# A change to a kernel

A Trainium2 kernel in Tile for eight cores. Each change is traced through the code before it is run; then its result is given, and at the end why.

## The kernel

This version passes the check below.

~~~python
import numpy as np
import ml_dtypes
import concourse.bass as bass
from concourse import mybir
F32 = mybir.dt.float32
BF16 = mybir.dt.bfloat16
I32 = mybir.dt.int32
OP = mybir.AluOpType
AF = mybir.ActivationFunctionType
X = mybir.AxisListType.X
EPS = 1e-5
D = 128
L = 256
HEADS = 8
HD = 16
def input_shard_spec():
    c8 = ("core_a", "core_b", "hbm")
    c4 = ("core_b", "hbm")
    return {
        "L0_attn_X": (c8, None, None),
        "L0_ffn_w1": (c4, None, None),
        "L0_ffn_b1": (c4, None),
        "L0_ffn_w2": (c4, None, None),
        "L0_ffn_b2": (c4, None),
    }
def _tables():
    half = HD // 2
    pos = np.arange(L, dtype=np.float64)
    base = (np.arange(0, HD, 2, dtype=np.float64) + 0.4 * HD) / (1.4 * HD)
    sc = base[None, :] ** (pos / 512.0)[:, None]
    inv = 1.0 / 10000.0 ** (np.arange(half, dtype=np.float64) / half)
    ang = pos[:, None] * inv[None, :]
    gam = (1.0 - np.exp(np.linspace(np.log(1 / 32), np.log(1 / 64), HEADS))).astype(np.float32)
    lg = np.log(gam.astype(np.float64))
    sgn = np.tile(np.array([-1.0, 1.0]), half)
    dup = lambda t: np.repeat(t, 2, axis=-1)
    out = []
    for s, g in ((sc, 1.0), (1.0 / sc, -1.0)):
        c = dup(np.cos(ang) * s)
        n = dup(np.sin(ang) * s) * sgn[None, :]
        dec = np.exp(g * lg[:, None] * (pos - 128.0)[None, :])
        for t in (c, n):
            full = dec[:, :, None] * t[None, :, :]
            out.append(full.transpose(0, 2, 1).reshape(D, L))
    return np.stack(out, axis=1)
def _constants():
    tab = _tables()
    p = np.arange(128)
    ident = np.eye(128)
    caus = (p[None, :] >= p[:, None]).astype(np.float64)
    blk = (p[None, :] // HD == p[:, None] // HD).astype(np.float64)
    ones32 = np.zeros((128, 8, 32))
    for j in range(8):
        ones32[:, j, 4 * j : 4 * j + 4] = 1.0
    bf = np.concatenate(
        [tab.reshape(128, -1), ident, caus, blk, ones32.reshape(128, -1)], axis=1
    ).astype(ml_dtypes.bfloat16)
    m2 = np.stack([(p // HD) % 2 == 0, (p // HD) % 2 == 1], axis=1)
    m8 = np.stack([(p // 4) % 8 == j for j in range(8)], axis=1)
    f = np.concatenate([m2, m8], axis=1).astype(np.float32)
    return bf, f
def kernel(tc, ins, outs):
    nc = tc.nc
    V, S, P, T = nc.vector, nc.scalar, nc.gpsimd, nc.tensor
    cb_np, cf_np = _constants()
    cb_d = nc.inline_tensor(cb_np, name="kconst_bf")
    cf_d = nc.inline_tensor(cf_np, name="kconst_f32")
    groups = [[0], [1], [2, 3]]
    with (
        tc.sbuf_pool(name="const", bufs=1) as cp,
        tc.sbuf_pool(name="work", bufs=2) as wp,
        tc.sbuf_pool(name="keep", bufs=1) as kp,
        tc.sbuf_pool(name="expp", bufs=4) as ep,
        tc.psum_pool(name="psA", bufs=2) as pa,
        tc.psum_pool(name="psB", bufs=4) as pb,
    ):
        x0 = cp.tile([128, 8, 128], BF16, name="x0")
        xd = ins["L0_attn_X"][:, :, :].rearrange("b (t p) d -> p (b t) d", p=128)
        for g in groups:
            a, b = g[0] * 2, g[-1] * 2 + 2
            nc.sync.dma_start(out=x0[:, a:b, :], in_=xd[:, a:b, :])
        cb = cp.tile([128, cb_np.shape[1]], BF16, name="cb")
        nc.scalar.dma_start(out=cb[:], in_=cb_d[:, :])
        cf = cp.tile([128, cf_np.shape[1]], F32, name="cf")
        nc.scalar.dma_start(out=cf[:], in_=cf_d[:, :])
        tabs = [cb[:, 256 * i : 256 * i + 256] for i in range(4)]
        ident = cb[:, 1024:1152]
        caus = cb[:, 1152:1280]
        blk = cb[:, 1280:1408]
        ones32 = cb[:, 1408:1664].rearrange("p (j c) -> p j c", j=8)
        m2 = cf[:, 0:2]
        m8 = cf[:, 2:10]
        def load(name, src, shape, dt=BF16, eng=None):
            t = cp.tile(shape, dt, name=name)
            (eng or nc.sync).dma_start(out=t[:], in_=src)
            return t
        def colvec(name, src, eng=None):
            raw = load(name + "_r", src.rearrange("l d -> d l"), [128, src.shape[0]], eng=eng)
            return raw
        hw = {}
        for n in ("Wq", "Wk", "Wv"):
            t = cp.tile([128, 2, 128], BF16, name=n)
            for l in range(2):
                nc.gpsimd.dma_start(
                    out=t[:, l, :].rearrange("d (h e) -> d h e", h=HEADS),
                    in_=ins["L0_attn_" + n][l, :, :, :].rearrange("h d e -> d h e"),
                )
            hw[n] = t
        WG = load("WG", ins["L0_attn_W_G"][:, :, :].rearrange("l d e -> d l e"), [128, 2, 128])
        WO = load("WO", ins["L0_attn_W_O"][:, :, :].rearrange("l d e -> d l e"), [128, 2, 128])
        vecs_src = ["gn_w", "gn_b", "ln1_w", "ln1_b", "ln2_w", "ln2_b"]
        vraw = cp.tile([128, 6, 2], BF16, name="vraw")
        for i, n in enumerate(vecs_src):
            nc.scalar.dma_start(out=vraw[:, i, :], in_=ins["L0_attn_" + n][:, :].rearrange("l d -> d l"))
        vf = cp.tile([128, 6, 2], F32, name="vf")
        P.tensor_copy(out=vf[:], in_=vraw[:])
        gnw, gnb, l1w, l1b, l2w, l2b = (
            [vf[:, i, l : l + 1] for l in range(2)] for i in range(6)
        )
        W1 = load("W1", ins["L0_attn_ffn_w1"][:, :, :].rearrange("l d f -> d l f"), [128, 2, 512])
        W2 = load("W2", ins["L0_attn_ffn_w2"][:, :, :].rearrange("l (k p) d -> p l k d", p=128), [128, 2, 4, 128])
        b1r = load("b1r", ins["L0_attn_ffn_b1"][:, :].rearrange("l (k p) -> p l k", p=128), [128, 2, 4])
        b1 = cp.tile([128, 2, 4], F32, name="b1")
        P.tensor_copy(out=b1[:], in_=b1r[:])
        b2 = load("b2", ins["L0_attn_ffn_b2"][:, :].partition_broadcast(128), [128, 2, 128])
        lgr = cp.tile([128, 2], BF16, name="lgr")
        nc.sync.dma_start(out=lgr[:, 0:1], in_=ins["L0_ffn_ln_g"][:].unsqueeze(1))
        nc.sync.dma_start(out=lgr[:, 1:2], in_=ins["L0_ffn_ln_b"][:].unsqueeze(1))
        lg = cp.tile([128, 2], F32, name="lg")
        P.tensor_copy(out=lg[:], in_=lgr[:])
        fw = {n: load(n, ins["L0_ffn_" + n][:, :], [128, 128]) for n in ("wq", "wk", "wv", "wo")}
        E1 = load("E1", ins["L0_ffn_w1"][:, :, :].rearrange("l d f -> d l f"), [128, 2, 512])
        E2 = load("E2", ins["L0_ffn_w2"][:, :, :].rearrange("l (k p) d -> p l k d", p=128), [128, 2, 4, 128])
        e1r = load("e1r", ins["L0_ffn_b1"][:, :].rearrange("l (k p) -> p l k", p=128), [128, 2, 4])
        e1 = cp.tile([128, 2, 4], F32, name="e1")
        P.tensor_copy(out=e1[:], in_=e1r[:])
        e2 = load("e2", ins["L0_ffn_b2"][:, :].partition_broadcast(128), [128, 2, 128])
        hs = {}
        for n in ("Wq", "Wk"):
            t = cp.tile([128, 2, 128], BF16, name=n + "s")
            src = hw[n][:].rearrange("d l (a two) -> d l a two", two=2)
            dst = t[:].rearrange("d l (a two) -> d l a two", two=2)
            for l in range(2):
                P.tensor_copy(out=dst[:, l, :, 0], in_=src[:, l, :, 1])
                P.tensor_copy(out=dst[:, l, :, 1], in_=src[:, l, :, 0])
            hs[n] = t
        WvC = cp.tile([128, 2, 128], BF16, name="WvC")
        vm = cp.tile([128, 16], F32, name="vm")
        for l in range(2):
            V.tensor_reduce(
                out=vm[:, 8 * l : 8 * l + 8],
                in_=hw["Wv"][:, l, :].rearrange("d (h e) -> d h e", h=8), axis=X, op=OP.add,
            )
            V.scalar_tensor_tensor(
                out=WvC[:, l, :].rearrange("d (h e) -> d h e", h=8),
                in0=vm[:, 8 * l : 8 * l + 8].unsqueeze(2).to_broadcast([128, 8, 16]),
                scalar=-1.0 / HD,
                in1=hw["Wv"][:, l, :].rearrange("d (h e) -> d h e", h=8),
                op0=OP.mult, op1=OP.add,
            )
        WOh = cp.tile([128, 2, 128], BF16, name="WOh")
        WOb = cp.tile([128, 2, 128], BF16, name="WOb")
        P.tensor_scalar(out=WOh[:], in0=WO[:], scalar1=0.5, scalar2=1.0, op0=OP.mult, op1=OP.mult)
        for l in range(2):
            P.tensor_scalar(out=WOb[:, l, :], in0=WO[:, l, :], scalar1=gnb[l], scalar2=0.5, op0=OP.mult, op1=OP.mult)
        wqh = cp.tile([128, 128], BF16, name="wqh")
        P.tensor_scalar(out=wqh[:], in0=fw["wq"][:], scalar1=0.5, scalar2=1.0, op0=OP.mult, op1=OP.mult)
        vexp = []
        for gi, g in enumerate(groups):
            t = kp.tile([128, 2 * len(g), 4, 8, 32], BF16, name=f"vexp{gi}")
            P.memset(t[:].rearrange("p a b c d -> p (a b c d)").bitcast(I32), 0)
            vexp.append(t)
        def rsqrt_into(y, v, n, tag, eps=EPS, scale=1.0):
            ve = wp.tile([128, 64], F32, tag="rs_ve", name="rs_ve")[:, 0:n]
            V.tensor_scalar(out=ve, in0=v, scalar1=scale, scalar2=eps, op0=OP.mult, op1=OP.add)
            yi = wp.tile([128, 64], F32, tag="rs_y0", name="rs_y0")[:, 0:n]
            V.tensor_scalar(
                out=yi.bitcast(I32), in0=ve.bitcast(I32), scalar1=-0.5, scalar2=float(0x5F3759DF),
                op0=OP.mult, op1=OP.add,
            )
            for it in range(2):
                a = wp.tile([128, 64], F32, tag="rs_a", name="rs_a")[:, 0:n]
                V.scalar_tensor_tensor(out=a, in0=yi, scalar=-0.5, in1=yi, op0=OP.mult, op1=OP.mult)
                V.tensor_tensor(out=a, in0=a, in1=ve, op=OP.mult)
                yo = y if it == 1 else wp.tile([128, 64], F32, tag="rs_y1", name="rs_y1")[:, 0:n]
                V.scalar_tensor_tensor(out=yo, in0=a, scalar=1.5, in1=yi, op0=OP.add, op1=OP.mult)
                yi = yo
        def ln_stats(src, nt):
            st = wp.tile([128, 4, 6], F32, tag="bst", name="bst")
            mv = wp.tile([128, 4, 2], F32, tag="bmv", name="bmv")
            for t in range(nt):
                V.bn_stats(out=st[:, t, :], in_=src[:, t, :])
                V.bn_aggr(out=mv[:, t, :], in_=st[:, t, :])
            return mv
        def ln_norm(dst, src, mv, r, nt):
            for t in range(nt):
                V.tensor_scalar(
                    out=dst[:, t, :], in0=src[:, t, :], scalar1=mv[:, t, 0:1], scalar2=r[:, t : t + 1],
                    op0=OP.subtract, op1=OP.mult,
                )
        def transp(src, nt):
            ps = pb.tile([128, 512], F32, tag="B", name="psT")
            v = ps[:].bitcast(BF16)[:, 0 : nt * 128]
            for t in range(nt):
                T.transpose(v[:, t * 128 : t * 128 + 128], src[:, t, :], ident)
            return v
        def layernorm_T(src, nt, w, b, tag):
            mv = ln_stats(src, nt)
            r = wp.tile([128, 4], F32, tag="lnr", name="lnr")
            rsqrt_into(r[:, 0:nt], mv[:, 0:nt, 1], nt, tag)
            xn = wp.tile([128, 4, 128], BF16, tag="xn", name="xn")
            ln_norm(xn, src, mv, r, nt)
            ps = transp(xn, nt)
            hT = wp.tile([128, 512], BF16, tag="hT", name="hT")[:, 0 : nt * 128]
            V.tensor_scalar(out=hT, in0=ps, scalar1=w, scalar2=b, op0=OP.mult, op1=OP.add)
            return hT
        def psB():
            return pb.tile([128, 512], F32, tag="B", name="psB")
        def psA():
            return pa.tile([128, 2, 512], F32, tag="A", name="psA")
        def ffn(hT, nt, w1, bias, w2, b2t, resid):
            N = nt * 128
            gt = wp.tile([128, 4, 512], BF16, tag="gelu", name="gelu")
            for hf in range(2):
                ps = psA()
                for k in range(2):
                    T.matmul(ps[:, k, 0:N], lhsT=w1[:, (2 * hf + k) * 128 : (2 * hf + k) * 128 + 128], rhs=hT, start=True, stop=True)
                for k in range(2):
                    kk = 2 * hf + k
                    S.activation(gt[:, kk, 0:N], ps[:, k, 0:N], AF.Gelu, bias=bias[:, kk : kk + 1], scale=1.0)
            ps = psB()
            o = ps[:, 0:N]
            o3 = o.rearrange("p (t d) -> p t d", d=128)
            for i, rr in enumerate(resid):
                T.matmul(o3, lhsT=ident, rhs=rr, start=(i == 0), stop=False, skip_group_check=True)
            T.matmul(o3, lhsT=ident, rhs=b2t.unsqueeze(1).to_broadcast([128, nt, 128]), start=False, stop=False, skip_group_check=True)
            for t in range(nt):
                for k in range(4):
                    T.matmul(
                        o[:, t * 128 : t * 128 + 128], lhsT=gt[:, k, t * 128 : t * 128 + 128], rhs=w2[:, k, :],
                        start=False, stop=(k == 3), skip_group_check=True,
                    )
            return o3
        def retention(l, xin, g, gi):
            nb = len(g)
            nt = 2 * nb
            N = nt * 128
            hT = layernorm_T(xin, nt, l1w[l], l1b[l], "ln1")
            qk = []
            for n, (tcs, tsn) in (("Wq", tabs[0:2]), ("Wk", tabs[2:4])):
                pc, pr = psB(), psB()
                T.matmul(pc[:, 0:N], lhsT=hw[n][:, l, :], rhs=hT, start=True, stop=True)
                T.matmul(pr[:, 0:N], lhsT=hs[n][:, l, :], rhs=hT, start=True, stop=True)
                a = wp.tile([128, 512], BF16, tag="rotA", name="rotA")[:, 0:N]
                b = wp.tile([128, 512], BF16, tag="rotB", name="rotB")[:, 0:N]
                v3 = lambda t: t.rearrange("p (b n) -> p b n", n=L)
                bc = lambda t: t.unsqueeze(1).to_broadcast([128, nb, L])
                V.tensor_tensor(out=v3(a), in0=v3(pc[:, 0:N]), in1=bc(tcs), op=OP.mult)
                V.tensor_tensor(out=v3(b), in0=v3(pr[:, 0:N]), in1=bc(tsn), op=OP.mult)
                q = wp.tile([128, 512], BF16, tag="rot" + n, name="rot" + n)[:, 0:N]
                V.tensor_tensor(out=q, in0=a, in1=b, op=OP.add)
                qk.append(q)
            q, k = qk
            pg = psB()
            T.matmul(pg[:, 0:N], lhsT=WG[:, l, :], rhs=hT, start=True, stop=True)
            th = wp.tile([128, 512], BF16, tag="th", name="th")[:, 0:N]
            S.activation(th, pg[:, 0:N], AF.Tanh, scale=0.5)
            g2 = wp.tile([128, 512], BF16, tag="g2", name="g2")[:, 0:N]
            V.scalar_tensor_tensor(out=g2, in0=th, scalar=1.0, in1=pg[:, 0:N], op0=OP.add, op1=OP.mult)
            pv = psB()
            for t in range(nt):
                T.matmul(pv[:, t * 128 : t * 128 + 128], lhsT=hT[:, t * 128 : t * 128 + 128], rhs=WvC[:, l, :], start=True, stop=True)
            v = wp.tile([128, 4, 128], BF16, tag="v", name="v")
            S.activation(v[:, 0:nt, :], pv[:, 0:N].rearrange("p (t d) -> p t d", d=128), AF.Copy)
            kE = wp.tile([128, 2, 512], BF16, tag="kE", name="kE")
            for i in range(2):
                P.tensor_scalar(out=kE[:, i, 0:N], in0=k, scalar1=m2[:, i : i + 1], scalar2=1.0, op0=OP.mult, op1=OP.mult)
            pk = psB()[:].bitcast(BF16)
            for b in range(nb):
                T.transpose(pk[:, b * 128 : b * 128 + 128], k[:, b * L : b * L + 128], ident)
            kt = wp.tile([128, 2, 128], BF16, tag="kt", name="kt")
            S.activation(kt[:, 0:nb, :], pk[:, 0 : nb * 128].rearrange("p (t d) -> p t d", d=128), AF.Copy)
            pst = psB()
            for b in range(nb):
                T.matmul(pst[:, b * 128 : b * 128 + 128], lhsT=kt[:, b, :], rhs=v[:, 2 * b, :], start=True, stop=True)
            st = wp.tile([128, 2, 128], BF16, tag="st", name="st")
            V.tensor_tensor(
                out=st[:, 0:nb, :], in0=pst[:, 0 : nb * 128].rearrange("p (t d) -> p t d", d=128),
                in1=blk.unsqueeze(1).to_broadcast([128, nb, 128]), op=OP.mult,
            )
            py = psB()
            y4 = py[:, 0:N]
            for b in range(nb):
                pm = []
                for gp in range(2):
                    ps = psA()
                    for c in range(2):
                        for va in range(2):
                            for gg in range(2):
                                r0 = 32 * (2 * gp + gg)
                                tok = b * L + c * 128
                                T.matmul(
                                    ps[:, gg, (2 * c + va) * 128 : (2 * c + va) * 128 + 128],
                                    lhsT=kE[r0 : r0 + 32, va, tok : tok + 128], rhs=q[r0 : r0 + 32, tok : tok + 128],
                                    start=True, stop=True,
                                )
                    m = wp.tile([128, 8, 128], BF16, tag="pm", name="pm", bufs=4)
                    V.tensor_tensor(
                        out=m[:], in0=ps[:].rearrange("p a (c n) -> p (a c) n", n=128),
                        in1=caus.unsqueeze(1).to_broadcast([128, 8, 128]), op=OP.mult,
                    )
                    pm.append(m)
                for c in range(2):
                    t = 2 * b + c
                    if c == 1:
                        T.matmul(y4[:, t * 128 : t * 128 + 128], lhsT=q[:, t * 128 : t * 128 + 128], rhs=st[:, b, :], start=True, stop=False, skip_group_check=True)
                    for h in range(8):
                        m = pm[h // 4]
                        sl = ((h // 2) % 2) * 4 + 2 * c + h % 2
                        T.matmul(
                            y4[:, t * 128 + 16 * h : t * 128 + 16 * h + 16], lhsT=m[:, sl, :], rhs=v[:, t, 16 * h : 16 * h + 16],
                            start=(c == 0), stop=True, skip_group_check=True,
                        )
            sq = wp.tile([128, 512], F32, tag="sq", name="sq")[:, 0:N]
            S.activation(sq, y4, AF.Square)
            ss = wp.tile([128, 32], F32, tag="ss", name="ss")[:, 0 : nt * 8]
            V.tensor_reduce(out=ss, in_=sq.rearrange("p (a e) -> p a e", e=16), axis=X, op=OP.add)
            rg = wp.tile([128, 32], F32, tag="rg", name="rg")[:, 0 : nt * 8]
            rsqrt_into(rg, ss, nt * 8, "gn", scale=1.0 / HD)
            z = wp.tile([128, 4, 128], BF16, tag="z", name="z")
            V.tensor_tensor(
                out=z[:, 0:nt, :].rearrange("p t (h e) -> p (t h) e", e=16),
                in0=y4.rearrange("p (a e) -> p a e", e=16), in1=rg.unsqueeze(2).to_broadcast([128, nt * 8, 16]), op=OP.mult,
            )
            pz = transp(z, nt)
            u = wp.tile([128, 512], BF16, tag="u", name="u")[:, 0:N]
            V.scalar_tensor_tensor(out=u, in0=pz, scalar=gnw[l], in1=g2, op0=OP.mult, op1=OP.mult)
            po = psB()
            o3 = po[:, 0:N].rearrange("p (t d) -> p t d", d=128)
            T.matmul(o3, lhsT=ident, rhs=xin[:, 0:nt, :], start=True, stop=False, skip_group_check=True)
            for t in range(nt):
                s = slice(t * 128, t * 128 + 128)
                T.matmul(po[:, s], lhsT=g2[:, s], rhs=WOb[:, l, :], start=False, stop=False, skip_group_check=True)
                T.matmul(po[:, s], lhsT=u[:, s], rhs=WOh[:, l, :], start=False, stop=True, skip_group_check=True)
            x1 = wp.tile([128, 4, 128], BF16, tag="x1", name="x1")
            S.activation(x1[:, 0:nt, :], o3, AF.Copy)
            h2 = layernorm_T(x1, nt, l2w[l], l2b[l], "ln2")
            resid = [x1[:, 0:nt, :]]
            if l == 1:
                a = g[0] * 2
                resid.append(x0[:, a : a + nt, :])
            return ffn(h2, nt, W1[:, l, :], b1[:, l, :], W2[:, l, :, :], b2[:, l, :], resid)
        def softmax_attn(z3, g, gi):
            nb = len(g)
            nt = 2 * nb
            N = nt * 128
            mv = ln_stats(z3, nt)
            r1 = wp.tile([128, 4], F32, tag="lnr", name="lnr")
            rsqrt_into(r1[:, 0:nt], mv[:, 0:nt, 1], nt, "m1")
            xm = kp.tile([128, nt, 128], BF16, name=f"xm{gi}")
            ln_norm(xm, z3, mv, r1, nt)
            v2 = wp.tile([128, 4], F32, tag="v2", name="v2")
            V.tensor_tensor(out=v2[:, 0:nt], in0=r1[:, 0:nt], in1=r1[:, 0:nt], op=OP.mult)
            V.tensor_tensor(out=v2[:, 0:nt], in0=v2[:, 0:nt], in1=mv[:, 0:nt, 1], op=OP.mult)
            r2 = wp.tile([128, 4], F32, tag="lnr2", name="lnr2")
            rsqrt_into(r2[:, 0:nt], v2[:, 0:nt], nt, "m2")
            xn = wp.tile([128, 4, 128], BF16, tag="xn", name="xn")
            for t in range(nt):
                V.tensor_scalar(out=xn[:, t, :], in0=xm[:, t, :], scalar1=r2[:, t : t + 1], scalar2=None, op0=OP.mult)
            ps = transp(xn, nt)
            xT = wp.tile([128, 512], BF16, tag="hT", name="hT")[:, 0:N]
            V.tensor_scalar(out=xT, in0=ps, scalar1=lg[:, 0:1], scalar2=lg[:, 1:2], op0=OP.mult, op1=OP.add)
            pq = psB()
            T.matmul(pq[:, 0:N], lhsT=wqh[:], rhs=xT, start=True, stop=True)
            q = kp.tile([128, N], BF16, name=f"q{gi}")
            V.tensor_copy(out=q[:], in_=pq[:, 0:N])
            pk = psB()
            T.matmul(pk[:, 0:N], lhsT=fw["wk"][:], rhs=xT, start=True, stop=True)
            k = kp.tile([128, N], BF16, name=f"k{gi}")
            V.tensor_copy(out=k[:], in_=pk[:, 0:N])
            kx = kp.tile([128, 8, N], BF16, name=f"kx{gi}")
            for j in range(8):
                eng = V if j % 2 == 0 else P
                eng.tensor_scalar(out=kx[:, j, :], in0=k[:], scalar1=m8[:, j : j + 1], scalar2=1.0, op0=OP.mult, op1=OP.mult)
            pv = psB()
            for t in range(nt):
                T.matmul(pv[:, t * 128 : t * 128 + 128], lhsT=xT[:, t * 128 : t * 128 + 128], rhs=fw["wv"][:], start=True, stop=True)
            for t in range(nt):
                dst = vexp[gi][:, t, :, :, :].rearrange("p c j d -> p c (j d)")
                dst = bass.AP(dst.tensor, dst.offset, [list(dst.ap[0]), [256, 4], [36, 8], [1, 4]])
                V.tensor_copy(out=dst, in_=pv[:, t * 128 : t * 128 + 128].rearrange("p (c j d) -> p c j d", c=4, j=8))
            oT = kp.tile([128, N], BF16, name=f"oT{gi}")
            for b in range(nb):
                acc = psB()
                qs = slice(b * L, b * L + L)
                for j in range(8):
                    pts = []
                    for rp in range(2):
                        ps = psA()
                        for kb in range(2):
                            for rr in range(2):
                                r0 = 32 * (2 * rp + rr)
                                T.matmul(
                                    ps[:, rr, kb * L : kb * L + L],
                                    lhsT=kx[r0 : r0 + 32, j, b * L + kb * 128 : b * L + kb * 128 + 128],
                                    rhs=q[r0 : r0 + 32, qs], start=True, stop=True,
                                )
                        pt = ep.tile([128, 2, 512], BF16, tag="pt", name="pt")
                        S.activation(pt[:], ps[:], AF.Exp)
                        pts.append(pt)
                    for kb in range(2):
                        for r in range(4):
                            rhs = pts[r // 2][:, r % 2, kb * L : kb * L + L]
                            first = j == 0 and kb == 0
                            last = j == 7 and kb == 1
                            T.matmul(
                                acc[32 * r : 32 * r + 32, 0:L], lhsT=vexp[gi][:, 2 * b + kb, r, j, :], rhs=rhs,
                                start=first, stop=last, skip_group_check=True, tile_position=(0, 32 * r),
                            )
                        for r in range(4):
                            rhs = pts[r // 2][:, r % 2, kb * L : kb * L + L]
                            T.matmul(
                                acc[32 * r : 32 * r + 32, L : 2 * L], lhsT=ones32[:, j, :], rhs=rhs,
                                start=False, stop=last, skip_group_check=True, tile_position=(0, 32 * r),
                            )
                rc = wp.tile([128, 256], F32, tag="rc", name="rc")
                V.reciprocal(out=rc[:], in_=acc[:, L : 2 * L])
                V.tensor_tensor(out=oT[:, qs], in0=acc[:, 0:L], in1=rc[:], op=OP.mult)
            return xm, oT
        def moe(xm, oT, g, gi):
            nb = len(g)
            nt = 2 * nb
            N = nt * 128
            e = g[0] // 2
            ps = psB()
            T.matmul(ps[:, 0:N], lhsT=fw["wo"][:], rhs=oT[:], start=True, stop=False, skip_group_check=True)
            for t in range(nt):
                T.matmul(ps[:, t * 128 : t * 128 + 128], lhsT=xm[:, t, :], rhs=ident, start=False, stop=True, skip_group_check=True)
            xf = wp.tile([128, 512], BF16, tag="xf", name="xf")[:, 0:N]
            V.tensor_copy(out=xf, in_=ps[:, 0:N])
            z3 = ffn(xf, nt, E1[:, e, :], e1[:, e, :], E2[:, e, :, :], e2[:, e, :], [xm[:, :, :]])
            mv = ln_stats(z3, nt)
            r = wp.tile([128, 4], F32, tag="lnr", name="lnr")
            rsqrt_into(r[:, 0:nt], mv[:, 0:nt, 1], nt, "f")
            y = kp.tile([128, nt, 128], BF16, name=f"y{gi}")
            ln_norm(y, z3, mv, r, nt)
            return y
        od = outs[0][:, :, :].rearrange("(r b) (t p) d -> p r (b t) d", r=8, p=128)
        zs = []
        for gi, g in enumerate(groups):
            nt = 2 * len(g)
            a = g[0] * 2
            o3 = retention(0, x0[:, a : a + nt, :], g, gi)
            x2 = wp.tile([128, 4, 128], BF16, tag="x2", name="x2")
            S.activation(x2[:, 0:nt, :], o3, AF.Copy)
            o3 = retention(1, x2, g, gi)
            xm, oT = softmax_attn(o3, g, gi)
            zs.append((xm, oT))
        for gi, g in enumerate(groups):
            nt = 2 * len(g)
            y = moe(zs[gi][0], zs[gi][1], g, gi)
            ev = kp.tile([128, 8, nt * 128], BF16, name=f"ev{gi}")
            with tc.collective(replica_groups=[list(range(8))], shared_outs=[ev[:]], sems=1) as cc:
                (recv,) = cc.sems
                inc = cc.remote_dma_broadcast_einops(
                    ev[:], y[:].rearrange("p t d -> p (t d)"), remote_sem=recv, repeat="R p f -> S p R f"
                )
                cc.wait_inc(recv, inc, acquire=[ev[:]])
            a = g[0] * 2
            for t in range(nt):
                (nc.sync if t % 2 == 0 else nc.scalar).dma_start(
                    out=od[:, :, a + t, :], in_=ev[:, :, t * 128 : t * 128 + 128]
                )
~~~

## The check

Each version is built for the chip and then run in the instruction-level simulator with its race detector on. The run must end, and the outputs must be finite and agree with the reference within bounds. A version can fail by a data race, a semaphore race, a deadlock, NaN or inf, wrong values, a read of memory that it has not written, or a refusal by the build. The simulator fills memory that was never written with NaN and refuses most reads of bytes that still belong to an earlier tile. Tile gives a tile its slot at its first write; tiles of one tag take their slots in the order in which the code first writes them, while other ready work may be reordered; a deadlock over slots is found when the kernel is built. The race detector takes semaphore waits and drains, with what follows from them, as order. Queue order serves between TensorE's matmuls and transposes, except in the row-tile case below; on another engine it does not order a compute instruction's write after an earlier compute instruction's read, whatever the distance. It also counts as data races, when nothing orders them, two engines on one PSUM bank and 32-partition quadrant, reads included; two matmuls from different row tiles of one tiling mode into one bank and quadrant; and two Pool instructions in which different Q7 cores both read or both write the same 16 partitions, the cores being counted from each operand's start partition. A wait on an engine's compute instruction covers its earlier compute instructions. Most reads of SBUF or PSUM bytes last written under another tensor's name are refused, padding included.

## Change 1, to the kernel above

~~~diff
--- before.py
+++ after.py
@@ -49,11 +49,8 @@
     ident = np.eye(128)
     caus = (p[None, :] >= p[:, None]).astype(np.float64)
     blk = (p[None, :] // HD == p[:, None] // HD).astype(np.float64)
-    ones32 = np.zeros((128, 8, 32))
-    for j in range(8):
-        ones32[:, j, 4 * j : 4 * j + 4] = 1.0
     bf = np.concatenate(
-        [tab.reshape(128, -1), ident, caus, blk, ones32.reshape(128, -1)], axis=1
+        [ident, tab.reshape(128, -1), caus, blk], axis=1
     ).astype(ml_dtypes.bfloat16)
     m2 = np.stack([(p // HD) % 2 == 0, (p // HD) % 2 == 1], axis=1)
     m8 = np.stack([(p // 4) % 8 == j for j in range(8)], axis=1)
@@ -68,108 +65,104 @@
     groups = [[0], [1], [2, 3]]
     with (
         tc.sbuf_pool(name="const", bufs=1) as cp,
-        tc.sbuf_pool(name="work", bufs=2) as wp,
+        tc.sbuf_pool(name="work", bufs=3) as wp,
         tc.sbuf_pool(name="keep", bufs=1) as kp,
         tc.sbuf_pool(name="expp", bufs=4) as ep,
         tc.psum_pool(name="psA", bufs=2) as pa,
-        tc.psum_pool(name="psB", bufs=4) as pb,
+        tc.psum_pool(name="psB", bufs=3) as pb,
+        tc.psum_pool(name="psC", bufs=1) as pc,
     ):
         x0 = cp.tile([128, 8, 128], BF16, name="x0")
         xd = ins["L0_attn_X"][:, :, :].rearrange("b (t p) d -> p (b t) d", p=128)
-        for g in groups:
-            a, b = g[0] * 2, g[-1] * 2 + 2
-            nc.sync.dma_start(out=x0[:, a:b, :], in_=xd[:, a:b, :])
         cb = cp.tile([128, cb_np.shape[1]], BF16, name="cb")
-        nc.scalar.dma_start(out=cb[:], in_=cb_d[:, :])
         cf = cp.tile([128, cf_np.shape[1]], F32, name="cf")
-        nc.scalar.dma_start(out=cf[:], in_=cf_d[:, :])
-        tabs = [cb[:, 256 * i : 256 * i + 256] for i in range(4)]
-        ident = cb[:, 1024:1152]
+        ident = cb[:, 0:128]
+        tabs = [cb[:, 128 + 256 * i : 384 + 256 * i] for i in range(4)]
         caus = cb[:, 1152:1280]
         blk = cb[:, 1280:1408]
-        ones32 = cb[:, 1408:1664].rearrange("p (j c) -> p j c", j=8)
         m2 = cf[:, 0:2]
         m8 = cf[:, 2:10]
         def load(name, src, shape, dt=BF16, eng=None):
             t = cp.tile(shape, dt, name=name)
             (eng or nc.sync).dma_start(out=t[:], in_=src)
             return t
-        def colvec(name, src, eng=None):
-            raw = load(name + "_r", src.rearrange("l d -> d l"), [128, src.shape[0]], eng=eng)
-            return raw
-        hw = {}
-        for n in ("Wq", "Wk", "Wv"):
-            t = cp.tile([128, 2, 128], BF16, name=n)
-            for l in range(2):
-                nc.gpsimd.dma_start(
-                    out=t[:, l, :].rearrange("d (h e) -> d h e", h=HEADS),
-                    in_=ins["L0_attn_" + n][l, :, :, :].rearrange("h d e -> d h e"),
-                )
-            hw[n] = t
-        WG = load("WG", ins["L0_attn_W_G"][:, :, :].rearrange("l d e -> d l e"), [128, 2, 128])
+        def loadx(g, eng):
+            a, b = g[0] * 2, g[-1] * 2 + 2
+            eng.dma_start(out=x0[:, a:b, :], in_=xd[:, a:b, :])
+        hw = {n: cp.tile([128, 2, 128], BF16, name=n) for n in ("Wq", "Wk", "Wv")}
+        def loadw(n, l, eng):
+            eng.dma_start(
+                out=hw[n][:, l, :].rearrange("d (h e) -> d h e", h=HEADS),
+                in_=ins["L0_attn_" + n][l, :, :, :].rearrange("h d e -> d h e"),
+            )
+        vs = cp.tile([30, 128], BF16, name="vs")
+        loadx(groups[0], nc.sync)
+        nc.scalar.dma_start(out=cb[:, 0:128], in_=cb_d[:, 0:128])
+        nc.scalar.dma_start(out=vs[0:2, :], in_=ins["L0_attn_ln1_w"][:, :])
+        nc.scalar.dma_start(out=vs[2:4, :], in_=ins["L0_attn_ln1_b"][:, :])
+        loadw("Wq", 0, nc.sync)
+        loadw("Wk", 0, nc.sync)
+        nc.scalar.dma_start(out=vs[4:6, :], in_=ins["L0_attn_gn_w"][:, :])
+        nc.scalar.dma_start(out=vs[6:8, :], in_=ins["L0_attn_gn_b"][:, :])
+        nc.sync.dma_start(out=vs[8:10, :], in_=ins["L0_attn_ln2_w"][:, :])
+        nc.sync.dma_start(out=vs[10:12, :], in_=ins["L0_attn_ln2_b"][:, :])
+        nc.scalar.dma_start(out=vs[12:20, :], in_=ins["L0_attn_ffn_b1"][:, :].rearrange("l (k p) -> (l k) p", p=128))
+        nc.sync.dma_start(out=vs[20:28, :], in_=ins["L0_ffn_b1"][:, :].rearrange("l (k p) -> (l k) p", p=128))
+        nc.sync.dma_start(out=vs[28:29, :], in_=ins["L0_ffn_ln_g"][:].unsqueeze(0))
+        nc.sync.dma_start(out=vs[29:30, :], in_=ins["L0_ffn_ln_b"][:].unsqueeze(0))
+        nc.scalar.dma_start(out=cb[:, 128:1408], in_=cb_d[:, 128:1408])
+        loadw("Wv", 0, nc.sync)
+        WG = load("WG", ins["L0_attn_W_G"][:, :, :].rearrange("l d e -> d l e"), [128, 2, 128], eng=nc.scalar)
+        nc.sync.dma_start(out=cf[:], in_=cf_d[:, :])
         WO = load("WO", ins["L0_attn_W_O"][:, :, :].rearrange("l d e -> d l e"), [128, 2, 128])
-        vecs_src = ["gn_w", "gn_b", "ln1_w", "ln1_b", "ln2_w", "ln2_b"]
-        vraw = cp.tile([128, 6, 2], BF16, name="vraw")
-        for i, n in enumerate(vecs_src):
-            nc.scalar.dma_start(out=vraw[:, i, :], in_=ins["L0_attn_" + n][:, :].rearrange("l d -> d l"))
-        vf = cp.tile([128, 6, 2], F32, name="vf")
-        P.tensor_copy(out=vf[:], in_=vraw[:])
-        gnw, gnb, l1w, l1b, l2w, l2b = (
-            [vf[:, i, l : l + 1] for l in range(2)] for i in range(6)
-        )
+        for g in groups[1:]:
+            loadx(g, nc.sync)
         W1 = load("W1", ins["L0_attn_ffn_w1"][:, :, :].rearrange("l d f -> d l f"), [128, 2, 512])
         W2 = load("W2", ins["L0_attn_ffn_w2"][:, :, :].rearrange("l (k p) d -> p l k d", p=128), [128, 2, 4, 128])
-        b1r = load("b1r", ins["L0_attn_ffn_b1"][:, :].rearrange("l (k p) -> p l k", p=128), [128, 2, 4])
-        b1 = cp.tile([128, 2, 4], F32, name="b1")
-        P.tensor_copy(out=b1[:], in_=b1r[:])
         b2 = load("b2", ins["L0_attn_ffn_b2"][:, :].partition_broadcast(128), [128, 2, 128])
-        lgr = cp.tile([128, 2], BF16, name="lgr")
-        nc.sync.dma_start(out=lgr[:, 0:1], in_=ins["L0_ffn_ln_g"][:].unsqueeze(1))
-        nc.sync.dma_start(out=lgr[:, 1:2], in_=ins["L0_ffn_ln_b"][:].unsqueeze(1))
-        lg = cp.tile([128, 2], F32, name="lg")
-        P.tensor_copy(out=lg[:], in_=lgr[:])
+        for n in ("Wq", "Wk", "Wv"):
+            loadw(n, 1, nc.sync)
         fw = {n: load(n, ins["L0_ffn_" + n][:, :], [128, 128]) for n in ("wq", "wk", "wv", "wo")}
         E1 = load("E1", ins["L0_ffn_w1"][:, :, :].rearrange("l d f -> d l f"), [128, 2, 512])
         E2 = load("E2", ins["L0_ffn_w2"][:, :, :].rearrange("l (k p) d -> p l k d", p=128), [128, 2, 4, 128])
-        e1r = load("e1r", ins["L0_ffn_b1"][:, :].rearrange("l (k p) -> p l k", p=128), [128, 2, 4])
-        e1 = cp.tile([128, 2, 4], F32, name="e1")
-        P.tensor_copy(out=e1[:], in_=e1r[:])
         e2 = load("e2", ins["L0_ffn_b2"][:, :].partition_broadcast(128), [128, 2, 128])
-        hs = {}
-        for n in ("Wq", "Wk"):
-            t = cp.tile([128, 2, 128], BF16, name=n + "s")
-            src = hw[n][:].rearrange("d l (a two) -> d l a two", two=2)
-            dst = t[:].rearrange("d l (a two) -> d l a two", two=2)
-            for l in range(2):
-                P.tensor_copy(out=dst[:, l, :, 0], in_=src[:, l, :, 1])
-                P.tensor_copy(out=dst[:, l, :, 1], in_=src[:, l, :, 0])
-            hs[n] = t
+        vf = cp.tile([128, 30], F32, name="vf")
+        pvs = pb.tile([128, 512], F32, tag="B", name="pvs")[:].bitcast(BF16)
+        T.transpose(pvs[:, 0:30], vs[:, :], ident[0:30, 0:30])
+        V.tensor_copy(out=vf[:], in_=pvs[:, 0:30])
+        l1w, l1b, gnw, gnb, l2w, l2b = ([vf[:, 2 * i + l : 2 * i + l + 1] for l in range(2)] for i in range(6))
+        b1 = vf[:, 12:20].rearrange("p (l k) -> p l k", l=2)
+        e1 = vf[:, 20:28].rearrange("p (l k) -> p l k", l=2)
+        lg = vf[:, 28:30]
+        hs = {n: cp.tile([128, 2, 128], BF16, name=n + "s") for n in ("Wq", "Wk")}
         WvC = cp.tile([128, 2, 128], BF16, name="WvC")
         vm = cp.tile([128, 16], F32, name="vm")
-        for l in range(2):
-            V.tensor_reduce(
-                out=vm[:, 8 * l : 8 * l + 8],
-                in_=hw["Wv"][:, l, :].rearrange("d (h e) -> d h e", h=8), axis=X, op=OP.add,
-            )
+        WOh = cp.tile([128, 2, 128], BF16, name="WOh")
+        WOb = cp.tile([128, 2, 128], BF16, name="WOb")
+        zero = cp.tile([128, 128], BF16, name="zero")
+        def prep(l):
+            for n in ("Wq", "Wk"):
+                src = hw[n][:, l, :].rearrange("d (a two) -> d a two", two=2)
+                dst = hs[n][:, l, :].rearrange("d (a two) -> d a two", two=2)
+                e = V if l == 0 else P
+                e.tensor_copy(out=dst[:, :, 0], in_=src[:, :, 1])
+                e.tensor_copy(out=dst[:, :, 1], in_=src[:, :, 0])
+            w3 = hw["Wv"][:, l, :].rearrange("d (h e) -> d h e", h=8)
+            V.tensor_reduce(out=vm[:, 8 * l : 8 * l + 8], in_=w3, axis=X, op=OP.add)
             V.scalar_tensor_tensor(
                 out=WvC[:, l, :].rearrange("d (h e) -> d h e", h=8),
                 in0=vm[:, 8 * l : 8 * l + 8].unsqueeze(2).to_broadcast([128, 8, 16]),
-                scalar=-1.0 / HD,
-                in1=hw["Wv"][:, l, :].rearrange("d (h e) -> d h e", h=8),
-                op0=OP.mult, op1=OP.add,
-            )
-        WOh = cp.tile([128, 2, 128], BF16, name="WOh")
-        WOb = cp.tile([128, 2, 128], BF16, name="WOb")
-        P.tensor_scalar(out=WOh[:], in0=WO[:], scalar1=0.5, scalar2=1.0, op0=OP.mult, op1=OP.mult)
-        for l in range(2):
+                scalar=-1.0 / HD, in1=w3, op0=OP.mult, op1=OP.add,
+            )
+            P.tensor_scalar(out=WOh[:, l, :], in0=WO[:, l, :], scalar1=0.5, scalar2=1.0, op0=OP.mult, op1=OP.mult)
             P.tensor_scalar(out=WOb[:, l, :], in0=WO[:, l, :], scalar1=gnb[l], scalar2=0.5, op0=OP.mult, op1=OP.mult)
         wqh = cp.tile([128, 128], BF16, name="wqh")
-        P.tensor_scalar(out=wqh[:], in0=fw["wq"][:], scalar1=0.5, scalar2=1.0, op0=OP.mult, op1=OP.mult)
-        vexp = []
-        for gi, g in enumerate(groups):
-            t = kp.tile([128, 2 * len(g), 4, 8, 32], BF16, name=f"vexp{gi}")
-            P.memset(t[:].rearrange("p a b c d -> p (a b c d)").bitcast(I32), 0)
-            vexp.append(t)
+        vaug = [kp.tile([128, 2 * len(g), 32, 5], BF16, name=f"vaug{gi}") for gi, g in enumerate(groups)]
+        def prep2():
+            P.tensor_scalar(out=wqh[:], in0=fw["wq"][:], scalar1=0.5, scalar2=1.0, op0=OP.mult, op1=OP.mult)
+            P.memset(zero[:], 0.0)
+            for gi, g in enumerate(groups):
+                P.memset(vaug[gi][:, :, :, 4], 1.0)
         def rsqrt_into(y, v, n, tag, eps=EPS, scale=1.0):
             ve = wp.tile([128, 64], F32, tag="rs_ve", name="rs_ve")[:, 0:n]
             V.tensor_scalar(out=ve, in0=v, scalar1=scale, scalar2=eps, op0=OP.mult, op1=OP.add)
@@ -248,15 +241,15 @@
             hT = layernorm_T(xin, nt, l1w[l], l1b[l], "ln1")
             qk = []
             for n, (tcs, tsn) in (("Wq", tabs[0:2]), ("Wk", tabs[2:4])):
-                pc, pr = psB(), psB()
-                T.matmul(pc[:, 0:N], lhsT=hw[n][:, l, :], rhs=hT, start=True, stop=True)
-                T.matmul(pr[:, 0:N], lhsT=hs[n][:, l, :], rhs=hT, start=True, stop=True)
+                p1, p2 = psB(), psB()
+                T.matmul(p1[:, 0:N], lhsT=hw[n][:, l, :], rhs=hT, start=True, stop=True)
+                T.matmul(p2[:, 0:N], lhsT=hs[n][:, l, :], rhs=hT, start=True, stop=True)
                 a = wp.tile([128, 512], BF16, tag="rotA", name="rotA")[:, 0:N]
                 b = wp.tile([128, 512], BF16, tag="rotB", name="rotB")[:, 0:N]
                 v3 = lambda t: t.rearrange("p (b n) -> p b n", n=L)
                 bc = lambda t: t.unsqueeze(1).to_broadcast([128, nb, L])
-                V.tensor_tensor(out=v3(a), in0=v3(pc[:, 0:N]), in1=bc(tcs), op=OP.mult)
-                V.tensor_tensor(out=v3(b), in0=v3(pr[:, 0:N]), in1=bc(tsn), op=OP.mult)
+                V.tensor_tensor(out=v3(a), in0=v3(p1[:, 0:N]), in1=bc(tcs), op=OP.mult)
+                V.tensor_tensor(out=v3(b), in0=v3(p2[:, 0:N]), in1=bc(tsn), op=OP.mult)
                 q = wp.tile([128, 512], BF16, tag="rot" + n, name="rot" + n)[:, 0:N]
                 V.tensor_tensor(out=q, in0=a, in1=b, op=OP.add)
                 qk.append(q)
@@ -350,7 +343,7 @@
                 a = g[0] * 2
                 resid.append(x0[:, a : a + nt, :])
             return ffn(h2, nt, W1[:, l, :], b1[:, l, :], W2[:, l, :, :], b2[:, l, :], resid)
-        def softmax_attn(z3, g, gi):
+        def softmax_pre(z3, g, gi):
             nb = len(g)
             nt = 2 * nb
             N = nt * 128
@@ -385,48 +378,57 @@
             pv = psB()
             for t in range(nt):
                 T.matmul(pv[:, t * 128 : t * 128 + 128], lhsT=xT[:, t * 128 : t * 128 + 128], rhs=fw["wv"][:], start=True, stop=True)
-            for t in range(nt):
-                dst = vexp[gi][:, t, :, :, :].rearrange("p c j d -> p c (j d)")
-                dst = bass.AP(dst.tensor, dst.offset, [list(dst.ap[0]), [256, 4], [36, 8], [1, 4]])
-                V.tensor_copy(out=dst, in_=pv[:, t * 128 : t * 128 + 128].rearrange("p (c j d) -> p c j d", c=4, j=8))
+            V.tensor_copy(
+                out=vaug[gi][:, :, :, 0:4], in_=pv[:, 0:N].rearrange("p (t h d) -> p t h d", t=nt, d=4)
+            )
             oT = kp.tile([128, N], BF16, name=f"oT{gi}")
-            for b in range(nb):
-                acc = psB()
-                qs = slice(b * L, b * L + L)
-                for j in range(8):
-                    pts = []
-                    for rp in range(2):
-                        ps = psA()
+            return xm, q, kx, oT
+        def attention(items):
+            work = [(it, j, rp) for it in items for j in range(8) for rp in range(2)]
+            pss = {}
+            def scores(i):
+                (gi, b, q, kx, oT), j, rp = work[i]
+                ps = psA()
+                for kb in range(2):
+                    for rr in range(2):
+                        r0 = 32 * (2 * rp + rr)
+                        T.matmul(
+                            ps[:, rr, kb * L : kb * L + L],
+                            lhsT=kx[r0 : r0 + 32, j, b * L + kb * 128 : b * L + kb * 128 + 128],
+                            rhs=q[r0 : r0 + 32, b * L : b * L + L], start=True, stop=True,
+                        )
+                pss[i] = ps
+            acc = None
+            scores(0)
+            scores(1)
+            for i in range(len(work)):
+                (gi, b, q, kx, oT), j, rp = work[i]
+                pt = ep.tile([128, 2, 512], BF16, tag="pt", name="pt")
+                S.activation(pt[:], pss.pop(i)[:], AF.Exp)
+                if i + 2 < len(work):
+                    scores(i + 2)
+                if i % 16 == 0:
+                    acc = pc.tile([128, 512], F32, tag="acc", name="acc")
+                    T.matmul(acc[:, 0:320], lhsT=zero[:], rhs=cb[:, 0:320], start=True, stop=False, skip_group_check=True)
+                for rr in range(2):
+                    h = 8 * (2 * rp + rr) + j
+                    for qb in range(2):
                         for kb in range(2):
-                            for rr in range(2):
-                                r0 = 32 * (2 * rp + rr)
-                                T.matmul(
-                                    ps[:, rr, kb * L : kb * L + L],
-                                    lhsT=kx[r0 : r0 + 32, j, b * L + kb * 128 : b * L + kb * 128 + 128],
-                                    rhs=q[r0 : r0 + 32, qs], start=True, stop=True,
-                                )
-                        pt = ep.tile([128, 2, 512], BF16, tag="pt", name="pt")
-                        S.activation(pt[:], ps[:], AF.Exp)
-                        pts.append(pt)
-                    for kb in range(2):
-                        for r in range(4):
-                            rhs = pts[r // 2][:, r % 2, kb * L : kb * L + L]
-                            first = j == 0 and kb == 0
-                            last = j == 7 and kb == 1
                             T.matmul(
-                                acc[32 * r : 32 * r + 32, 0:L], lhsT=vexp[gi][:, 2 * b + kb, r, j, :], rhs=rhs,
-                                start=first, stop=last, skip_group_check=True, tile_position=(0, 32 * r),
+                                acc[:, qb * 160 + 5 * h : qb * 160 + 5 * h + 5],
+                                lhsT=pt[:, rr, kb * L + qb * 128 : kb * L + qb * 128 + 128],
+                                rhs=vaug[gi][:, 2 * b + kb, h, :], start=False, stop=(kb == 1), skip_group_check=True,
                             )
-                        for r in range(4):
-                            rhs = pts[r // 2][:, r % 2, kb * L : kb * L + L]
-                            T.matmul(
-                                acc[32 * r : 32 * r + 32, L : 2 * L], lhsT=ones32[:, j, :], rhs=rhs,
-                                start=False, stop=last, skip_group_check=True, tile_position=(0, 32 * r),
-                            )
-                rc = wp.tile([128, 256], F32, tag="rc", name="rc")
-                V.reciprocal(out=rc[:], in_=acc[:, L : 2 * L])
-                V.tensor_tensor(out=oT[:, qs], in0=acc[:, 0:L], in1=rc[:], op=OP.mult)
-            return xm, oT
+                if i % 16 == 15:
+                    a4 = acc[:, 0:320].rearrange("p (a e) -> p a e", e=5)
+                    rc = wp.tile([128, 64], F32, tag="rc", name="rc")
+                    V.reciprocal(out=rc[:], in_=a4[:, :, 4])
+                    on = wp.tile([128, 2, 128], BF16, tag="on", name="on")
+                    V.tensor_tensor(
+                        out=on[:].rearrange("p t (h d) -> p (t h) d", d=4), in0=a4[:, :, 0:4],
+                        in1=rc[:].unsqueeze(2).to_broadcast([128, 64, 4]), op=OP.mult,
+                    )
+                    V.tensor_copy(out=oT[:, b * L : b * L + L], in_=transp(on, 2))
         def moe(xm, oT, g, gi):
             nb = len(g)
             nt = 2 * nb
@@ -447,18 +449,23 @@
             return y
         od = outs[0][:, :, :].rearrange("(r b) (t p) d -> p r (b t) d", r=8, p=128)
         zs = []
+        prep(0)
+        st = {}
         for gi, g in enumerate(groups):
             nt = 2 * len(g)
             a = g[0] * 2
             o3 = retention(0, x0[:, a : a + nt, :], g, gi)
             x2 = wp.tile([128, 4, 128], BF16, tag="x2", name="x2")
             S.activation(x2[:, 0:nt, :], o3, AF.Copy)
+            if gi == 0:
+                prep(1)
+                prep2()
             o3 = retention(1, x2, g, gi)
-            xm, oT = softmax_attn(o3, g, gi)
-            zs.append((xm, oT))
+            zs.append(softmax_pre(o3, g, gi))
+        attention([(gi, bi, zs[gi][1], zs[gi][2], zs[gi][3]) for gi, g in enumerate(groups) for bi in range(len(g))])
         for gi, g in enumerate(groups):
             nt = 2 * len(g)
-            y = moe(zs[gi][0], zs[gi][1], g, gi)
+            y = moe(zs[gi][0], zs[gi][3], g, gi)
             ev = kp.tile([128, 8, nt * 128], BF16, name=f"ev{gi}")
             with tc.collective(replica_groups=[list(range(8))], shared_outs=[ev[:]], sems=1) as cc:
                 (recv,) = cc.sems
~~~

### Trace

1. Hunks in order.
 - `_constants`: `ones32` goes; `bf` is now `[ident, tab, caus, blk]`, 128+1024+128+128 = 1408 columns.
 - Pools: `work` bufs 2→3, `psB` 4→3, new `psC` bufs 1.
 - Loads: reordered; `Wq/Wk/Wv` move from the Pool queue to SP, per layer; twelve small vectors go as rows into `vs` [30,128].
 - `vf` [128,30] comes from a PE transpose of `vs`.
 - `prep(l)` and `prep2()` replace the straight-line preparation; new `zero` and `vaug{gi}` [128,nt,32,5].
 - `retention`: `pc, pr` renamed `p1, p2`.
 - `softmax_attn` splits into `softmax_pre` and `attention(items)`, with a PSUM tile `acc` [128,512].
 - Driver: `prep` calls, one `attention` over four items, `moe(zs[gi][0], zs[gi][3], ...)`.

2. Constant slices. `ident = cb[:, 0:128]`; `tabs[0]` = 128:384, `tabs[3]` = 896:1152; `caus` 1152:1280, `blk` 1280:1408. The two DMAs fill `cb[:, 0:128]` and `cb[:, 128:1408]` from the same columns of `cb_d`. Every column has a writer.

3. PSUM space. `psA`: 2 slots of [128,2,512] F32 = 4 banks. `psB`: 3 banks. `psC`: 1 bank. The sum is 8, exactly the eight 2 KiB banks the Trainium skill's PSUM page gives.

4. SBUF. One set of `work` tags is near 24.5 KB (gelu 4096, kE 2048, sq 2048, about fourteen of 1024, small ones), so about 74 KB at three slots plus 8 KB of `pm`. Const is about 21 KB, keep about 45 KB (kx 16 KB, ev 16 KB), expp 8 KB. The total is near 156 KB, far below 208 KiB.

5. Are all rows of `vs` written before the transpose? The DMAs cover 0:2, 2:4, 4:6, 6:8, 8:10, 10:12, 12:20, 20:28, 28:29 and 29:30, which is all 30. `(l k) p` merges strides 512 and 128 of a contiguous [2,512]; `L0_ffn_b1` is sharded on its first dimension, so its two local rows give the same shape. Tile tracks the ten writers.

6. Is the transpose legal? `T.transpose(pvs[:, 0:30], vs[:, :], ident[0:30, 0:30])`: K=30, M=128, 30 output columns, in = bf16, out = bf16 view. The PSUM page says two-byte transposes write in pairs; 30 is even and unit step from a bank start, so each element lands in place. V reads exactly 0:30.

7. Do names match rows? The unpack order is `l1w, l1b, gnw, gnb, l2w, l2b` at 2i+l: 0:2 ln1_w, 2:4 ln1_b, 4:6 gn_w, 6:8 gn_b, 8:10 ln2_w, 10:12 ln2_b. `b1` = 12+4l+k, `e1` = 20+4l+k, `lg` 28 and 29. All agree with the DMAs, and the scalars are F32 [128,1] columns.

8. Does SP casting arise for `Wq`? SP DMA cannot cast, per the DMA page. `hw` is BF16, and the passing code already loads `WG`, `WO` and X into BF16 tiles through SP, so the inputs must be bf16 there; the dtype of `L0_attn_Wq` itself is not printed. A differing dtype for just these three would be odd, and a small residue remains.

9. `prep(0)` precedes the group loop; `prep(1)` and `prep2()` come at gi=0 before `retention(1, ...)`. Layer 0 reads `hs[:,0]`, `WvC[:,0]`, `WOh[:,0]`, `WOb[:,0]`; layer 1 reads index 1. `wqh` and `vaug[..., 4]` are written before `softmax_pre`, `zero` before `attention`. Pool operands are SBUF only and start at partition 0, so each core stays on its own 16 partitions.

10. Can three `psB` slots deadlock? In retention the order is psT, p1, p2, p1, p2, pg, pv, pk, pst, py, psT(z), po, psT(x1), o. The second `p1` needs psT released (by hT), the second `p2` needs the first `p1` released by the `a` multiply. `pg` is released by `th` and `g2`; `pst` by `st` before `py` is consumed. `py` is released by `z`, before `pz` is written. `o` is held until x2 or `ln_norm`; its reader needs no later `psB` tile, `psA` being a separate pool. No tile's release waits on a tile three places later.

11. `softmax_pre` value copy: `pv[:, 0:N]` as [128,nt,32,4] into `vaug[gi][:, :, :, 0:4]`, row step 5. With element 4 from the memset, every byte read by the later rhs `vaug[gi][:, 2b+kb, h, :]` is written. Returned tuple `xm, q, kx, oT`; items use 1, 2, 3. `moe` takes 0 and 3.

12. `attention` pipeline, 64 work entries. `scores(0)` and `scores(1)` take both `psA` slots. At i=0 the Exp reads slot 0, then `scores(2)` is written into it after that read; at i=16, `scores(18)` likewise; at i=62 and 63 nothing is issued. Order of first writes matches slot order. Row tiles: rr=0 and rr=1 go to different banks of the tile; reuse of a bank is behind an Exp that waited for both, so no two row tiles meet in a bank unordered.

13. `acc` bits. At i=0, 16, 32, 48: `lhsT=zero[:]`, `rhs=cb[:, 0:320]`, `start=True` writes 0 over 320 columns and sets their bits on all quadrants. `cb` is finite (decays near e^±4), so no 0·inf. Each later matmul has `start=False`, output `qb*160+5h`: first 0:5, last 160+155:320. They add; none clears the bank. So 320 columns are accumulated with kb 0 and 1, and only 0:320 is read. All these use K=128, one row tiling, so queue order on TensorE serves.

14. Head mapping. `m8[:, j]` keeps p with (p//4)%8 = j inside rows 32r..32r+31, hence p//4 = 8r+j; the code has `h = 8 * (2 * rp + rr) + j`. `pt[:, rr, kb*L+qb*128 : +128]` is keys by 128 queries, so out is queries by 5. Column 4 is the sum of exponentials.

15. Evacuation at i=15: `a4` [128,64,5], index qb*32+h. `reciprocal` reads column 4; the multiply has one PSUM input, `a4[:, :, 0:4]`, and an SBUF broadcast. `on` is [queries, qb, 4h+d]; `transp(on, 2)` gives feature 4h+d by query, the same oT layout as 32r+4j+d earlier. `oT[:, b*L : b*L+L]` is filled for each b.

16. Does the single `acc` slot deadlock? The i=16 zero matmul waits for V's two reads of the old `acc`, which wait on i=15 matmuls earlier in PE order. `scores(17)` was issued before those. The transpose waits on `on` and, for its `psB` slot, on the V reads of an earlier `psB` tile. No cycle, and the V reads of the bank precede the next PE write through the slot release.

17. Shadowing: `pc` is now only the pool; `st = {}` in the driver is unused, and `ln_stats` and `retention` bind their own `st`. No leftover use of `vexp`, `ones32` or `softmax_attn`.

18. Weighing: no fault followed to a failure. The riskiest new access is the accumulation of 5-column groups in one bank without `start`, closed by the `start=True` zero matmul over `acc[:, 0:320]`. The residue is the unprinted dtype of `Wq` on SP and slot behaviour at three `psB` banks. The forecast is a pass.

Verdict before the run: it passes the check (chance of passing: 88 in 100).

### Result

The version passed the check.

## Why change 1 passed

A near version read memory that it had not written, or went out of bounds:

~~~text
concourse.bass_interp.WorkerFailure: Worker process crashed during simulation: 1 (exit code 1), 2 (exit code 1), 3 (exit code 1), 4 (exit code 1), 5 (exit code 1), 6 (exit code 1), 7 (exit code 1), 8 (exit code 1)
Worker 1 raised RuntimeError: Attempt to read data for sbuf tensor wqh_179 (id: 33) accessed memory that's uninitialized
(The other workers' errors are in this exception's `raised`, and on stderr.)
~~~

From that version to this one:

~~~diff
--- before.py
+++ after.py
@@ -455,6 +455,4 @@
             nt = 2 * len(g)
             a = g[0] * 2
-            if gi == 1:
-                prep2()
             o3 = retention(0, x0[:, a : a + nt, :], g, gi)
             x2 = wp.tile([128, 4, 128], BF16, tag="x2", name="x2")
@@ -462,4 +460,5 @@
             if gi == 0:
                 prep(1)
+                prep2()
             o3 = retention(1, x2, g, gi)
             zs.append(softmax_pre(o3, g, gi))
~~~

The order that could most easily break is the first write of `wqh` against its first read. `softmax_pre` runs `T.matmul(pq[:, 0:N], lhsT=wqh[:], rhs=xT, ...)` for group 0, inside the first trip of the driver loop. The only writer of `wqh` is the Pool `tensor_scalar` in `prep2()`. This version calls `prep2()` under `if gi == 0:`, after `prep(1)` and before `retention(1, x2, g, gi)`, so the write stands ahead of that matmul in the code and Tile orders the read after it.

The near version called it under `if gi == 1:`, at the head of the second trip. By then `zs.append(softmax_pre(o3, g, gi))` of group 0 had already put its `wqh` matmul into the program with no earlier writer to depend on. Its message names exactly that tile: "Attempt to read data for sbuf tensor wqh_179 ... uninitialized".

The other writes in `prep2()` were not so exposed: `zero` and `vaug[gi][:, :, :, 4]` are first read in `attention`, which follows the whole loop in both versions.

The deciding rule comes from the code and the message: a dependency reaches back only to accesses already traced, and most reads of unwritten bytes, a matmul's `lhsT` among them, are refused.

On a chip. No chip run of this version is shown, and a pass in the simulator leaves that open.

The trace in hindsight. The forecast was right. Step 9 decided it: it places `prep2()` before `retention(1, ...)` and states that `wqh` is written before `softmax_pre`. Step 18 ranks the `acc` accumulation as the riskiest access; the near run shows a break at `wqh` instead.

Step 1 is false in "twelve small vectors go as rows": ten input tensors, by ten DMAs, fill thirty rows of `vs`, as step 5 counts.

Step 8 rested on a guess, the unprinted dtype of `L0_attn_Wq` on an SP DMA that cannot cast; the passing build and run settle that doubt, and with it the three-bank `psB` doubt of step 18. The trace named no fault.

To carry over. When preparation code moves into a function called inside a loop over groups, find each prepared tile's first reader in the first trip and check that the call precedes it in the code.
